# Second-layer router columns folded into the value projection of the attention stage, with its PSUM banks, semaphores and turn order reworked

A Trainium2 kernel in raw Bass, reviewed for correctness before it was run.

## The reference

~~~python
import numpy as np
import jax
import jax.numpy as jnp
def _softmax(x, axis=-1):
    return jax.nn.softmax(x, axis=axis)
def _gelu(x):
    return jax.nn.gelu(x, approximate=True)
def _silu(x):
    return jax.nn.silu(x)
def _sigmoid(x):
    return jax.nn.sigmoid(x)
def _layernorm(x, axis=-1, eps=1e-05):
    m = jnp.mean(x, axis=axis, keepdims=True)
    v = jnp.var(x, axis=axis, keepdims=True)
    return (x - m) / jnp.sqrt(v + eps)
def _scatter_add(tgt, idx, src, axis=0):
    return tgt.at[idx].add(src)
def _segment_sum(src, seg, n):
    return jax.ops.segment_sum(src, seg, n)
kernel_name = 'mk_macaron_d1_jaxref_r4_c71fda'
def setup_inputs(seed: int=0):
    np.random.seed(seed)
    _w = jnp.asarray
    def _L0_attn_setup():
        import jax, jax.numpy as jnp
        import numpy as np
        D_MODEL = 256
        key = jax.random.key(seed)
        kx, kq, kk, kv, ko = jax.random.split(key, 5)
        s = 1.0 / np.sqrt(D_MODEL)
        return {'x': jax.random.normal(kx, (4, 1024, D_MODEL), dtype=jnp.float32), 'W_q': jax.random.normal(kq, (D_MODEL, D_MODEL), dtype=jnp.float32) * s, 'W_k': jax.random.normal(kk, (D_MODEL, D_MODEL), dtype=jnp.float32) * s, 'W_v': jax.random.normal(kv, (D_MODEL, D_MODEL), dtype=jnp.float32) * s, 'W_o': jax.random.normal(ko, (D_MODEL, D_MODEL), dtype=jnp.float32) * s}
    _L0_attn_in = _L0_attn_setup()
    def _L0_ffn_setup():
        import jax, jax.numpy as jnp
        import numpy as np
        B, S, H, FF, E = (4, 1024, 256, 1024, 8)
        EPS = 1e-05
        key = jax.random.key(seed)
        ks = jax.random.split(key, 8)
        std = 0.02
        return {'x': jax.random.normal(ks[0], (B, S, H), jnp.float32), 'norm_weight': jnp.ones((H,), jnp.float32), 'router_w': jax.random.normal(ks[1], (E, H), jnp.float32) * std, 'router_b': jnp.zeros((E,), jnp.float32), 'fc1_w': jax.random.normal(ks[2], (E, FF, H), jnp.float32) * std, 'fc1_b': jnp.zeros((E, FF), jnp.float32), 'fc2_w': jax.random.normal(ks[3], (E, H, FF), jnp.float32) * std, 'fc2_b': jnp.zeros((E, H), jnp.float32)}
    _L0_ffn_in = _L0_ffn_setup()
    _d = {'L0_attn_x': _L0_attn_in['x'], 'L0_attn_W_q': _L0_attn_in['W_q'], 'L0_attn_W_k': _L0_attn_in['W_k'], 'L0_attn_W_v': _L0_attn_in['W_v'], 'L0_attn_W_o': _L0_attn_in['W_o'], 'L0_ffn_norm_weight': _L0_ffn_in['norm_weight'], 'L0_ffn_router_w': _L0_ffn_in['router_w'], 'L0_ffn_router_b': _L0_ffn_in['router_b'], 'L0_ffn_fc1_w': _L0_ffn_in['fc1_w'], 'L0_ffn_fc1_b': _L0_ffn_in['fc1_b'], 'L0_ffn_fc2_w': _L0_ffn_in['fc2_w'], 'L0_ffn_fc2_b': _L0_ffn_in['fc2_b']}
    _x0 = _d['L0_attn_x']
    _d['L0_attn_x'] = jax.random.normal(jax.random.fold_in(jax.random.key(seed), 1), (32, 512, 256), dtype=_x0.dtype)
    del _x0
    return _d
def reference(L0_attn_x, L0_attn_W_q, L0_attn_W_k, L0_attn_W_v, L0_attn_W_o, L0_ffn_norm_weight, L0_ffn_router_w, L0_ffn_router_b, L0_ffn_fc1_w, L0_ffn_fc1_b, L0_ffn_fc2_w, L0_ffn_fc2_b):
    def _L0_attn_ref(x, W_q, W_k, W_v, W_o):
        import jax, jax.numpy as jnp
        import numpy as np
        D_MODEL = 256
        B, T, D = x.shape
        q = jnp.einsum('btd,ed->bte', x, W_q)
        k = jnp.einsum('btd,ed->bte', x, W_k)
        v = jnp.einsum('btd,ed->bte', x, W_v)
        scale = 1.0 / jnp.sqrt(jnp.asarray(D, x.dtype))
        scores = jnp.einsum('bqd,bkd->bqk', q, k) * scale
        causal = jnp.tril(jnp.ones((T, T), dtype=bool))
        scores = jnp.where(causal, scores, -jnp.inf)
        att = jax.nn.softmax(scores, axis=-1)
        y = jnp.einsum('bqk,bkd->bqd', att, v)
        out = jnp.einsum('btd,ed->bte', y, W_o)
        return out
    def _L0_ffn_ref(x, norm_weight, router_w, router_b, fc1_w, fc1_b, fc2_w, fc2_b):
        import jax, jax.numpy as jnp
        import numpy as np
        B, S, H, FF, E = (4, 1024, 256, 1024, 8)
        EPS = 1e-05
        b, s, h = x.shape
        T = b * s
        e = router_w.shape[0]
        cap = T // e
        x_flat = x.reshape(T, h)
        xn = x_flat * jax.lax.rsqrt(jnp.mean(x_flat * x_flat, axis=-1, keepdims=True) + EPS) * norm_weight
        logits = xn @ router_w.T + router_b
        probs = jax.nn.softmax(logits, axis=-1)
        gates, idx = jax.lax.top_k(probs.T, cap)
        xe = xn[idx]
        hmid = jnp.einsum('ech,efh->ecf', xe, fc1_w) + fc1_b[:, None, :]
        hmid = jax.nn.gelu(hmid, approximate=False)
        ye = jnp.einsum('ecf,ehf->ech', hmid, fc2_w) + fc2_b[:, None, :]
        flat_idx = idx.reshape(-1)
        weighted = (ye * gates[..., None]).reshape(-1, h)
        out = jnp.zeros((T, h), x.dtype).at[flat_idx].add(weighted)
        gate_sums = jnp.zeros((T, 1), x.dtype).at[flat_idx].add(gates.reshape(-1, 1))
        out = out / jnp.maximum(gate_sums, 1e-09)
        return out.reshape(b, s, h)
    x = L0_attn_x
    x = x + 0.5 * _L0_ffn_ref(_layernorm(x, axis=-1), L0_ffn_norm_weight, L0_ffn_router_w, L0_ffn_router_b, L0_ffn_fc1_w, L0_ffn_fc1_b, L0_ffn_fc2_w, L0_ffn_fc2_b)
    x = x + _L0_attn_ref(_layernorm(x, axis=-1), L0_attn_W_q, L0_attn_W_k, L0_attn_W_v, L0_attn_W_o)
    x = x + 0.5 * _L0_ffn_ref(_layernorm(x, axis=-1), L0_ffn_norm_weight, L0_ffn_router_w, L0_ffn_router_b, L0_ffn_fc1_w, L0_ffn_fc1_b, L0_ffn_fc2_w, L0_ffn_fc2_b)
    return x
_drawn_inputs = setup_inputs
def setup_inputs(seed=0):
    import zlib
    import numpy as np
    out = dict(_drawn_inputs(seed))
    spreads = {'L0_ffn_norm_weight': (1.0, 0.2),
     'L0_ffn_router_b': (0.0, 0.525),
     'L0_ffn_fc1_b': (0.0, 0.276),
     'L0_ffn_fc2_b': (0.0, 0.1)}
    factors = {}
    for name, (base, spread) in spreads.items():
        noise = np.random.default_rng([zlib.crc32(name.encode()), seed]).standard_normal(out[name].shape)
        drawn = base * np.exp(spread * noise) if base else spread * noise
        out[name] = jnp.asarray(drawn.astype(out[name].dtype))
    for name, factor in factors.items():
        out[name] = (out[name] * factor).astype(out[name].dtype)
    return out
~~~

## The kernel before

This version passed the check below.

Parts that the change does not touch are left out, as marked.

~~~python
from contextlib import ExitStack
import concourse.bass as bass
from concourse import mybir
from concourse.alu_op_type import AluOpType as ALU
F32 = mybir.dt.float32
F16 = mybir.dt.float16
BF16 = mybir.dt.bfloat16
I32 = mybir.dt.int32
U32 = mybir.dt.uint32
U16 = mybir.dt.uint16
I16 = mybir.dt.int16
ACT = mybir.ActivationFunctionType
AX = mybir.AxisListType
class Steps:
    def __init__(self, engine, sem):
        self.engine, self.sem, self.n = engine, sem, 0
    def done(self, instruction):
        instruction.then_inc(self.sem, 1)
        self.n = self.n + 1
    def sync(self):
        self.engine.wait_ge(self.sem, self.n)
    def link(self, instruction):
# ... lines 23 to 27 left out
def macaron(nc, x, wq, wk, wv, wo, wo_t, norm_w, router_t, router_b, fc1_t, fc1_b, fc2_t, fc2_b, out):
    P = 128
    B, S, D = x.shape
    T = B * S
    NE, _, FF = fc1_t.shape
    CAP = T // NE
    NT = T // P
    KD = D // P
    KF = FF // P
    TG = S // P
    NG = T // S
    NC = CAP // S
    SLOTS = CAP // P
    FC1 = (2, 3, 7)
    EPS = 1e-5
    WS = 64.0
    HS = 16.0
    YS = WS * HS
    SCORE = 1.0 / (D ** 0.5 * WS)
    XS = 16.0
    BITS = 30
    ROUNDS = ((BITS - 16) // 2, 8)
    SEARCH = sum(ROUNDS)
    OPENS = (0, ROUNDS[0])
    UNITS = [4.0 ** (n - 1 - i) for n in ROUNDS for i in range(n)]
    KEYS = T * NE // P
    FOLD = 64
    KEEP = 4
    TURN = 8
    HF = 4
    PER = P // NE
    RING = 4
    WIDE = 8
    YS_RING = 4
    SOFT = (((0, 10), (10, 20), (20, 28), (28, 32)), ((0, 16), (16, 24), (24, 28), (28, 32)))
    SOON = (22, 30, 34)
    KEYED = NT // PER - 1
    LOWS = (8, 10, 11, 13)
# ... lines 66 to 68 left out
    x1_d = nc.dram_tensor("x1_d", [T, D], F32).ap()
    z_d = nc.dram_tensor("z_d", [T, D], F32).ap()
    gate_d = nc.dram_tensor("gate_d", [NE * T, 1], F32).ap()
# ... lines 72 to 74 left out
    with ctx:
        def sb(name, shape, dt, stack=ctx):
            return stack.enter_context(nc.sbuf_tensor(name, shape, dt))
        def sem(name):
            return ctx.enter_context(nc.semaphore(name))
# ... lines 80 to 109 left out
        rw = sb("rw", [P, KD, NE], F32)
        rws = sb("rws", [P, KD, NE], F32)
        rw_hl = sb("rw_hl", [P, KD, 2, NE], F16)
        lsum = sb("lsum", [P, 2, 2, TG, NE], F32)
        g_h = sb("g_h", [P, KD, D], F16)
        g_l = sb("g_l", [P, KD, D], F16)
        m_h = sb("m_h", [P, KD, D], F16)
        m_l = sb("m_l", [P, KD, D], F16)
        logits = sb("logits", [P, NT, NE], F32)
        mv = sb("mv", [P, RING, TG, 2], F32)
        halves = sb("halves", [P, 2, 2, TG, 4], F32)
        quarter = sb("quarter", [P, 2, TG], F32)
        bst = sb("bst", [P, RING, TG, 6], F32)
        nt = sb("nt", [P, 3, RING, TG], F32)
        zs = sb("zs", [P, WIDE + 2, TG], F32)
        r16 = sb("r16", [P, KD, 2, NE], F32)
        r16_hl = sb("r16_hl", [P, KD, 2, 2, NE], F16)
        rprod = sb("rprod", [P, TG, 2, NE], F32)
        zb = sb("zb", [P, RING, TG], F32)
        zall = sb("zall", [P, NT], F32)
        minus_x = sb("minus_x", [P, P], F16)
        rowv = sb("rowv", [P, 2, P], F32)
        bstx = sb("bstx", [P, TG, 6], F32)
        mvx = sb("mvx", [P, TG, 2], F32)
# ... lines 134 to 226 left out
        ps = [ctx.enter_context(nc.psum_tensor(f"ps{i}", [P, 2, 512], F32)) for i in range(4)]
# ... lines 228 to 264 left out
        s_o, s_x2 = sem("s_o"), sem("s_x2")
        s_u, s_uh, s_ul = sem("s_u"), sem("s_uh"), sem("s_ul")
        s_v, s_vh, s_vl = sem("s_v"), sem("s_vh"), sem("s_vl")
        s_zrh, s_zrl, s_zc = sem("s_zrh"), sem("s_zrl"), sem("s_zc")
        s_rr, s_rrd = sem("s_rr"), sem("s_rrd")
        s_lows = sem("s_lows")
        s_zrw, s_vrh, s_fin = sem("s_zrw"), sem("s_vrh"), sem("s_fin")
        s_rprod = sem("s_rprod")
        s_aux, s_trp = sem("s_aux"), sem("s_trp")
        s_mv2, s_scale2, s_z2 = sem("s_mv2"), sem("s_scale2"), sem("s_z2")
        def landed_rows(n):
            whole, layer = 16 * TG * (n // 2 + 1), n // (NC * NE)
            return whole - 16 * TG * (layer + 1) if n % 2 == 0 else whole
        def batch(layer, b):
# ... lines 279 to 282 left out
        LATE = 9
# ... lines 284 to 298 left out
        DEPTH = 6
        WARM = 20
        EARLY = 3
        FINAL = NC * NE
# ... lines 303 to 308 left out
        ENGINES = 5
# ... lines 310 to 313 left out
        def _(sp):
# ... lines 315 to 335 left out
            def ffn_loads(layer):
                N0, E0 = layer * NC * NE, layer * NE
                LAST = NC * NE
# ... lines 339 to 341 left out
                def w2_in(E):
                    wait(sp, s_w2, 4 * E)
                    wait(sp, s_b2, E)
                    sp.dma_start(w2_st[:, :, :], fc2_t[E - E0].rearrange("(k p) d -> p k d", p=P)).then_inc(s_w2d, 16)
                    sp.dma_start(b2_st[:, :], fc2_b[E - E0].rearrange("(a d) -> a d", a=1).broadcast_to([P, D])).then_inc(s_b2d, 16)
                def columns(n):
                    wait(sp, s_h, KF * (n - 1))
# ... lines 349 to 375 left out
            def x_in(c):
                wait(sp, s_x2, TG * (c - WIDE + 1))
                sp.dma_start(xa[:, c % WIDE, :, 0:D], group(x1_d, c)).then_inc(s_in[c % WIDE], 16)
            def turned_rows(z):
                sp.wait_ge(s_zrl, z + 1)
# ... lines 381 to 414 left out
        def _(pool):
# ... lines 416 to 484 left out
            def ffn_rows(layer, rows, acc):
                N0, E0 = layer * NC * NE, layer * NE
                LAST = NC * NE
                def gather(n, t0=0, t1=TG):
# ... lines 489 to 492 left out
                    for t in range(t0, t1):
                        k = TG * c + t
                        landed = s_first[t] if n == N0 else s_xe[n % 2]
                        pool.indirect_dma_start(xe[:, n % 2, t, :], None, rows,
                                                bass.IndirectOffsetOnAxis(ap=tok[:, E % 3, k:k + 1].bitcast(U32), axis=0)).then_inc(landed, 16)
                def weights(lo, hi):
                    if lo < hi:
                        last = N0 + (hi - 1) // TG
# ... lines 501 to 508 left out
                def scatter(n, t0=0, t1=TG):
                    E, c = divmod(n, NC)
                    for t in range(t0, t1):
# ... lines 512 to 515 left out
                        pool.indirect_dma_start(acc, bass.IndirectOffsetOnAxis(ap=tok[:, E % 3, k:k + 1].bitcast(U32), axis=0),
                                                scaled_rows(n)[:, t, :], None, compute_op=ALU.add).then_inc(s_sc[n % YS_RING], 16)
                def scatter_blocks(lo, hi):
                    if lo < hi:
                        pool.wait_ge(s_ys, TG * N0 + hi)
                        pool.sem_inc(s_passed[0], 1)
                    for block in range(lo, hi):
# ... lines 523 to 578 left out
            def row_low(z):
                pool.wait_ge(s_zrh, z + 1)
                pool.tensor_tensor(zr[:, :, 1, :], zz[:, z % 2], zr[:, :, 0, :], ALU.subtract).then_inc(s_zrl, 1)
            def first_factors(c):
                pool.wait_ge(s_mv, c + (NG // 2 + 1))
                wait(pool, s_z, c - 1)
                wait(pool, s_lge, c + (NG - WIDE + 1))
                row_factors(c % 2, 1, c % WIDE, sigma[:, c % WIDE:c % WIDE + 1, :]).then_inc(s_scale, 1)
            ffn_rows(0, xf, x1_d)
            def second_logits(n):
# ... lines 589 to 592 left out
                pool.tensor_tensor(logits[:, rows, :], logits[:, rows, :], rb[:, :].unsqueeze(1).broadcast_to([P, TG, NE]),
                                   ALU.add).then_inc(s_fin, 1)
            def att_turn(c):
                z, r = c - 1, c - 5
                if on(r):
                    pool.wait_ge(s_mv2, r + 1)
                    wait(pool, s_z2, r - 1)
                    wait(pool, s_fin, r - 1)
                    row_factors(2 + r % 2, 1, WIDE + r % 2).then_inc(s_scale2, 1)
                    second_logits(r)
# ... lines 603 to 614 left out
        def _(act):
            steps = Steps(act, s_act)
            def copy(dst, src, **kw):
                return act.activation(dst, src, ACT.Copy, **kw)
            act.wait_ge(s_small, 16 * 4)
            steps.link(copy(nws[:, :], nw[:, :], scale=WS))
            for k in range(KD):
                last = copy(rws[:, k, :], rw[:, k, :], scale=nws[:, k:k + 1])
            last.then_inc(s_split, 1)
            def attention_weights(n, k):
                act.wait_ge(s_gm, KD * (n + 1))
                copy((g_h, m_h)[n][:, k, :], bank(4 + n)[:, k * D:(k + 1) * D], scale=WS).then_inc(s_gmh, 1)
            def high(g, k):
                act.wait_ge(s_tp, KD * g + (k + 1))
                if k == 0:
                    wait(act, s_lg, g - 2)
                copy(zt_h[:, g % 3, k, :], ps[g % 2][:, k, :], scale=XS).then_inc(s_th, 1)
            def low(g, k):
                act.wait_ge(s_rem, KD * g + (k + 1))
                copy(zt_l[:, g % 3, k, :], ps[g % 2][:, k, :], scale=XS).then_inc(s_tl, 1)
            def exponents(layer, b):
                act.wait_ge(s_soft, batch(layer, b))
# ... lines 637 to 645 left out
            def route(layer):
# ... lines 647 to 650 left out
                for i in range(SEARCH):
# ... lines 652 to 660 left out
                    with nc.allow_low_precision(reason="sums of signs up to 1024 are exact in float16"):
                        act.activation(junk_a[:, :], key, ACT.Sign, bias=at[:, 2:3], scale=-1.0, accum_out=signs[:, 2:3]).then_inc(s_signs, 1)
                    if layer == 0 and 6 <= i < 6 + 2 * KD:
                        attention_weights((i - 6) // KD, (i - 6) % KD)
                    if i == 2:
                        copy(flat(p_r[:, :, :]), flat(ps[0][:, :, :])).then_inc(s_prr, 1)
            def rows(dst, src, at, zat, part):
                for t in part:
                    last = act.activation(dst[:, t, :], src[:, t, 0:D], ACT.Identity, bias=zb[:, at, t:t + 1], scale=zs[:, zat, t:t + 1])
                return last
            def z_rows(z, half):
                if half == 0:
                    act.wait_ge(s_scale, z + (NG // 2 + 1))
                    wait(act, s_zrl, z - 1)
                    rows(zz[:, z % 2], xa[:, z % WIDE], z % 2, z % WIDE, (0, 1))
                else:
                    rows(zz[:, z % 2], xa[:, z % WIDE], z % 2, z % WIDE, (2, 3)).then_inc(s_z, 1)
            def z_high(z):
                act.wait_ge(s_z, z + 1)
                wait(act, s_zc, 16 * TG * z)
                copy(zr[:, :, 0, :], zz[:, z % 2]).then_inc(s_zrh, 1)
            def ffn(layer):
                N0, E0 = layer * NC * NE, layer * NE
                LAST = NC * NE
                def rows_hi(n):
# ... lines 686 to 688 left out
                    for t in range(TG):
                        if layer == 1 and n == N0:
                            act.wait_ge(s_first[t], 16 * (layer + 1))
                        if layer == 1:
                            copy(xs[:, t, 0, :], xe[:, n % 2, t, :]).then_inc(s_xsh, 1)
                        else:
                            act.wait_ge(s_zbx, n + 2 if n > 0 else 2 * t // TG + 1)
                            act.activation(xs[:, t, 0, :], xe[:, n % 2, t, :], ACT.Identity, bias=zbx[:, n % 2, t:t + 1],
                                           scale=zsx[:, n % 2, t:t + 1]).then_inc(s_xsh, 1)
                def gelu(n, f):
                    e = n // NC - E0
# ... lines 700 to 703 left out
                    act.activation(hf[:, f % HF, :], bank(FC1[f % 3]), ACT.Gelu, bias=b1[:, e, f:f + 1],
                                   scale=1.0 / WS).then_inc(s_gelu, 1)
                    act.wait_ge(s_gelu, KF * n + f + 1)
                    copy(hid_h[:, n % 2, f, :], hf[:, f % HF, :], scale=HS).then_inc(s_hh, 1)
                def w1_hi(E, k):
                    if k == 0:
                        act.wait_ge(s_w1d, 16 * (E + 1))
                        wait(act, s_h, KF * NC * (E - 1))
                    copy(w1_h[:, E % 2, k, :], w1_st[:, k, :], scale=nws[:, k:k + 1]).then_inc(s_w1h, 1)
                def w2_hi(E, h):
                    if h == 0:
                        act.wait_ge(s_w2d, 16 * (E + 1))
                        wait(act, s_y, TG * NC * (E - 1))
                    part = slice(h * KF // 4, (h + 1) * KF // 4)
                    copy(w2_h[:, E % 2, part, :], w2_st[:, part, :], scale=WS).then_inc(s_w2h, 1)
                def y_out(n, t):
                    E, c = divmod(n, NC)
# ... lines 721 to 724 left out
                    act.wait_ge(s_yb, TG * n + t + 1)
                    copy(scaled_rows(n)[:, t, :], yb[:, n % 2, t, :], scale=weight[:, E % 3, k:k + 1]).then_inc(s_ys, 1)
                act.activation(warm[:, :], nws[:, 0:1], ACT.Gelu)
                for k in range(KD):
# ... lines 729 to 760 left out
            ffn(0)
            def hi_half(ready, n, dst, done, k):
                act.wait_ge(ready, KD * n + (k + 1))
                copy(dst[:, k, :], bank(4 + k)).then_inc(done, 1)
            def v_hi(n, h):
                act.wait_ge(s_v, KD * n + (h + 1))
                copy(v_h[:, n % 2, 2 * h:2 * h + 2, 0:D], bank(4 + h).rearrange("p (t d) -> p t d", d=D)).then_inc(s_vh, 1)
            def v_router_hi(n):
                act.wait_ge(s_rprod, n + 1)
                wait(act, s_o, TG * (n - 1))
                copy(v_h[:, n % 2, :, D:D + NE], rprod[:, :, 1, :]).then_inc(s_vrh, 1)
            def pth(a, q):
                act.wait_ge(s_ptp, TG * a + (q + 1))
                wait(act, s_o, TG * a + (q - 1))
                copy(pt_h[:, q % 2, 0:P * (q + 1)], bank(6 + q % 2)[:, 0:P * (q + 1)]).then_inc(s_pth, 1)
            def att_turn(c):
                z, f, a, r = c - 1, c - 3, c - 4, c - 5
                def exponent(q):
                    act.wait_ge(s_max, TG * a + (q + 1))
                    wait(act, s_ptp, TG * (a - 1) + (q + 1))
                    if q == 0:
                        wait(act, s_x2, TG * (a - 1))
                    act.activation(pr[:, q, 0:P * (q + 1)], bank(q)[:, 0:P * (q + 1)], ACT.Exp,
                                   bias=nbias[:, q:q + 1], scale=SCORE, accum_out=rsum[:, a % 2, q:q + 1]).then_inc(s_prob, 1)
                if on(a):
                    v_router_hi(a)
                    exponent(0)
                    exponent(1)
                    exponent(2)
                    pth(a, 0)
                    pth(a, 1)
                    exponent(3)
# ... lines 793 to 801 left out
                    hi_half(s_u, f, u_h, s_uh, 1)
                if c - 1 in SOON:
                    exponents(1, SOON.index(c - 1))
                if on(a):
                    pth(a, 2)
                    pth(a, 3)
                if on(z):
                    z_rows(z, 1)
                if on(f) and c > EARLY:
                    v_hi(f, 0)
                if on(z):
                    z_high(z)
                if on(r):
                    act.wait_ge(s_scale2, r + 1)
                    wait(act, s_zst[r % 2], 16 * (r // 2))
                    rows(z2[:, r % 2], x2[:, r % 2], 2 + r % 2, WIDE + r % 2, (0, 1))
# ... lines 818 to 827 left out
        def _(dve):
# ... lines 829 to 835 left out
            link(dve.tensor_scalar(same_one[:, :], apart[:, :], 0.0, None, ALU.is_equal))
            link(dve.tensor_scalar(same_two[:, :], same_one[:, :], 2.0, None, ALU.mult))
            link(dve.tensor_scalar(same_neg[:, :], same_one[:, :], -1.0, None, ALU.mult))
            def attention_weights(n, k):
                dve.wait_ge(s_gmh, KD * (n + 1))
                lo, hi = ((g_l, g_h), (m_l, m_h))[n]
                dve.scalar_tensor_tensor(lo[:, k, :], bank(4 + n)[:, k * D:(k + 1) * D], WS, hi[:, k, :],
                                         ALU.mult, ALU.subtract).then_inc(s_lows, 1)
            def router_columns(step):
                dve.wait_ge(s_rr, step)
                if step == 1:
                    for k in range(KD):
                        link(dve.scalar_tensor_tensor(r16[:, k, 0, :], bank(4)[:, 0:NE], -1.0 / D, rws[:, k, :], ALU.mult, ALU.add))
# ... lines 849 to 851 left out
                    last = dve.tensor_copy(wo_r[:, :, :], bank(0)[:, NE:NE + KD * NE].rearrange("p (k e) -> p k e", k=KD))
                else:
                    last = dve.tensor_copy(r16[:, :, 1, :], bank(0)[:, 4 * NE:4 * NE + KD * NE].rearrange("p (k e) -> p k e", k=KD))
                last.then_inc(s_rrd, 1)
            def router_halves():
                dve.wait_ge(s_rrd, 3)
                link(dve.tensor_copy(r16_hl[:, :, 0], r16[:, :, :, :]))
                dve.tensor_tensor(r16_hl[:, :, 1], r16[:, :, :, :], r16_hl[:, :, 0], ALU.subtract)
            def stats(src, turn):
                for t in range(TG):
                    steps.done(dve.bn_stats(bst[:, turn, t, :], src[:, t, 0:D]))
                steps.sync()
                dve.sem_inc(s_passed[1], 1)
                for t in range(TG):
                    last = dve.bn_aggr(mv[:, turn, t, :], bst[:, turn, t, :])
                return last
            def pair_logits(w):
                dve.wait_ge(s_lg, 2 * w + 2)
                wait(dve, s_lge, 2 * w - 2)
                dve.wait_ge(s_scale, w + 1)
                halves = ps[3 - w % 2][:, :, 0:2 * TG * NE].rearrange("p v (t half e) -> p v t e half", half=2, e=NE)
# ... lines 873 to 875 left out
                dve.scalar_tensor_tensor(logits[:, 2 * w * TG:2 * (w + 1) * TG, :], lsum[:, w % 2].rearrange("p v t e -> p (v t) e"), 1.0 / (WS * XS),
                                         zall[:, 2 * w * TG:2 * (w + 1) * TG].unsqueeze(2).broadcast_to([P, 2 * TG, NE]),
                                         ALU.mult, ALU.mult).then_inc(s_lge, 2)
            def row_of(k, part):
                return rowv[:, k, part].unsqueeze(2).broadcast_to([P, part.stop - part.start, NE])
            def shares_from(layer, b):
                part = tiles_of(layer, b)
                now = logits[:, part, :]
                dve.wait_ge(s_lge, NG * layer + SOFT[layer][b][1])
                if layer == 0:
                    link(dve.tensor_tensor(now, now, rb[:, :].unsqueeze(1).broadcast_to([P, part.stop - part.start, NE]), ALU.add))
                else:
                    dve.wait_ge(s_fin, SOFT[layer][b][1])
                link(dve.tensor_reduce(rowv[:, 0, part], now, AX.X, ALU.max))
                dve.tensor_tensor(now, now, row_of(0, part), ALU.subtract).then_inc(s_soft, 1)
            def shares(layer, b):
                part = tiles_of(layer, b)
# ... lines 893 to 916 left out
            def route(layer):
# ... lines 918 to 933 left out
                for part in range(2):
                    ranked = top[:, :].bitcast(I16) if part == 0 else key_low[:, :]
                    for i in range(ROUNDS[part]):
                        at = ahead_of[:, rounds, :] if i == 0 else cand[:, :]
                        for j in range(2):
                            for h in range(2):
                                half = slice(h * KEYS // 2, (h + 1) * KEYS // 2)
                                dve.tensor_scalar(masks[:, j, half], ranked[:, half], at[:, j:j + 1], None, ALU.is_ge).then_inc(s_cnt, 1)
                        final = i == ROUNDS[part] - 1
                        if final:
# ... lines 944 to 1002 left out
            def choice_4(layer):
                steps.done(dve.tensor_reduce(n_above[:, rest], above[:, rest, :], AX.X, ALU.add))
                steps.done(dve.memset(prev[:, 1:2], 0.0))
                link(dve.tensor_copy(prev[:, 2:NE], scan[:, 1:NE - 1, P - 1]))
                dve.tensor_tensor(n_equal[:, rest], scan[:, rest, P - 1], prev[:, rest], ALU.subtract).then_inc(s_aux, 1)
            def choice_5(layer):
                wait_tr(layer, 3)
# ... lines 1010 to 1062 left out
            def first_stats(c):
                dve.wait_ge(s_in[c % WIDE], 16 * (NG // WIDE + c // WIDE + 1))
                wait(dve, s_scale, c + (NG // 2 - 1))
                stats(xa[:, c % WIDE], c % 2).then_inc(s_mv, 1)
            def ffn(layer):
                N0, E0 = layer * NC * NE, layer * NE
                LAST = NC * NE
# ... lines 1070 to 1087 left out
                def rows_lo(n, t0=0, t1=TG):
# ... lines 1089 to 1093 left out
                    for t in range(t0, t1):
                        dve.wait_ge(s_xsh, TG * n + t + 1)
                        dve.tensor_tensor(xs[:, t, 1, :], xe[:, n % 2, t, :], xs[:, t, 0, :], ALU.subtract).then_inc(s_xsl, 1)
                def hidden_lo(n, f):
                    dve.wait_ge(s_hh, KF * n + f + 1)
                    dve.scalar_tensor_tensor(hid_l[:, n % 2, f, :], hf[:, f % HF, :], HS, hid_h[:, n % 2, f, :],
                                             ALU.mult, ALU.subtract).then_inc(s_hl, 1)
                def w1_lo(E, k):
                    dve.wait_ge(s_w1h, KD * E + k + 1)
                    dve.scalar_tensor_tensor(w1_l[:, E % 2, k, :], w1_st[:, k, :], nws[:, k:k + 1], w1_h[:, E % 2, k, :],
                                             ALU.mult, ALU.subtract).then_inc(s_w1, 1)
                def b2_rows(E):
                    dve.wait_ge(s_b2d, 16 * (E + 1))
# ... lines 1107 to 1113 left out
                def w2_lo(E, h):
                    dve.wait_ge(s_w2h, 4 * E + h + 1)
                    part = slice(h * KF // 4, (h + 1) * KF // 4)
                    dve.scalar_tensor_tensor(flat(w2_l[:, E % 2, part, :]), flat(w2_st[:, part, :]), WS, flat(w2_h[:, E % 2, part, :]),
                                             ALU.mult, ALU.subtract).then_inc(s_w2, 1)
                def first_turns(m, t):
                    if (m, t) == (0, 1):
# ... lines 1121 to 1204 left out
            route(0)
            ffn(0)
            def lo_half(ready, n, dst, hi, done, k):
                dve.wait_ge(ready, KD * n + (k + 1))
                dve.tensor_tensor(dst[:, k, :], bank(4 + k), hi[:, k, :], ALU.subtract).then_inc(done, 1)
            def v_lo(n, h):
                dve.wait_ge(s_vh, KD * n + (h + 1))
                part = slice(2 * h, 2 * h + 2)
                dve.tensor_tensor(v_l[:, n % 2, part, 0:D], bank(4 + h).rearrange("p (t d) -> p t d", d=D), v_h[:, n % 2, part, 0:D],
                                  ALU.subtract).then_inc(s_vl, 1)
            def router_sums(n):
                halves = bank(7)[:, 0:4 * TG * NE].rearrange("p (t half two e) -> p t half two e", half=2, two=2, e=NE)
                dve.wait_ge(s_zrw, n + 1)
                wait(dve, s_lge, n + NG)
                dve.tensor_reduce(rprod[:, :, :, :], halves.rearrange("p t half two e -> p t two e half"), AX.X, ALU.add).then_inc(s_rprod, 1)
            def router_products(n):
                dve.wait_ge(s_rprod, n + 1)
                dve.wait_ge(s_scale, n + (NG // 2 + 1))
                dve.wait_ge(s_vrh, n + 1)
                dve.scalar_tensor_tensor(xa[:, n % WIDE, :, D:D + NE], rprod[:, :, 0, :], 1.0 / WS,
                                         sigma[:, n % WIDE, :].unsqueeze(2).broadcast_to([P, TG, NE]), ALU.mult, ALU.mult)
                dve.tensor_tensor(v_l[:, n % 2, :, D:D + NE], rprod[:, :, 1, :], v_h[:, n % 2, :, D:D + NE], ALU.subtract).then_inc(s_lge, 1)
            def ptl(a, q):
                dve.wait_ge(s_pth, TG * a + (q + 1))
                dve.tensor_tensor(pt_l[:, q % 2, 0:P * (q + 1)], bank(6 + q % 2)[:, 0:P * (q + 1)],
                                  pt_h[:, q % 2, 0:P * (q + 1)], ALU.subtract).then_inc(s_ptl, 1)
            def residual(a, q, v, ring):
                if q == 0:
                    wait(dve, s_z2, a - 1)
                    wait(dve, s_x2st[v], 16 * (a // 2))
                    wait(dve, s_fin, a - 1)
                    dve.wait_ge(s_lge, NG + a + 1)
                    dve.wait_ge(s_prob, TG * (a + 1))
                    link(dve.tensor_scalar(rinv[:, :], rsum[:, v, :], WS, None, ALU.mult))
                    link(dve.reciprocal(rinv[:, :], rinv[:, :]))
                dve.wait_ge(s_o, TG * a + (q + 1))
                dve.scalar_tensor_tensor(x2[:, v, q, :], bank(q)[:, 0:D + NE], rinv[:, q:q + 1], xa[:, ring, q, :],
                                         ALU.mult, ALU.add).then_inc(s_x2, 1)
            def att_turn(c):
# ... lines 1244 to 1246 left out
                    dve.wait_ge(s_s, TG * a + (q + 1))
                    if q == 0:
                        wait(dve, s_prob, TG * a)
                    link(dve.tensor_reduce(nmax[:, q:q + 1], bank(q)[:, 0:P * (q + 1)], AX.X, ALU.max, negate=True))
                    dve.tensor_scalar(nbias[:, q:q + 1], nmax[:, q:q + 1], SCORE, None, ALU.mult).then_inc(s_max, 1)
                if on(a):
                    router_sums(a)
                    biases(0)
                    biases(1)
                    router_products(a)
                    biases(2)
                    biases(3)
                    ptl(a, 0)
                    ptl(a, 1)
                if on(r):
                    dve.wait_ge(s_x2, TG * (r + 1))
# ... lines 1263 to 1267 left out
                    lo_half(s_uh, f, u_l, u_h, s_ul, 0)
                    lo_half(s_uh, f, u_l, u_h, s_ul, 1)
                if on(a):
                    residual(a, 0, v, ring)
                    ptl(a, 2)
                    ptl(a, 3)
                    residual(a, 1, v, ring)
                if on(f):
                    v_lo(f, 0)
                if on(c) and c > EARLY:
                    first_stats(c)
                if on(a):
                    residual(a, 2, v, ring)
                if on(f):
                    v_lo(f, 1)
                if on(a):
                    residual(a, 3, v, ring)
                if c in SOON:
                    shares_from(1, SOON.index(c))
                if c - 2 in SOON:
                    shares(1, SOON.index(c - 2))
            for c in range(EARLY, NG + DEPTH):
                att_turn(c)
# ... lines 1291 to 1294 left out
        def _(pe):
            def split3(dst, lhs, rhs, first=True, last=True):
                (lh, ll), (rh, rl) = lhs, rhs
                pe.matmul(dst, lh, rh, start=first, stop=False)
# ... lines 1299 to 1308 left out
            def router_columns(step):
# ... lines 1310 to 1325 left out
                last.then_inc(s_rr, 1)
            def logit_products(b, hi, lo):
                for t in range(TG):
                    for k in range(KD):
# ... lines 1330 to 1342 left out
            def remainder(g, k):
                pe.wait_ge(s_th, KD * g + (k + 1))
                pe.matmul(ps[g % 2][:, k, :], minus_x[:, :], zt_h[:, g % 3, k, :], start=False, stop=True, skip_group_check=True).then_inc(s_rem, 1)
            def lg(g, v):
                pe.wait_ge(s_tl, KD * (g + 1))
                wait(pe, s_lge, (g // 2 - 1) * 2)
                logit_products(6 - g // 2 % 2 * 2 + v, zt_h[:, g % 3], zt_l[:, g % 3]).then_inc(s_lg, 1)
            router_columns(1)
# ... lines 1351 to 1359 left out
            def route(layer):
# ... lines 1361 to 1373 left out
                for i in range(SEARCH):
# ... lines 1375 to 1392 left out
                    pe.wait_ge(s_signs, SEARCH * layer + i + 1)
                    pe.matmul(bank(7)[:, 0:3], same_neg[:, :], signs[:, :], start=False, stop=True).then_inc(s_tot, 1)
                    if layer == 0 and i == 2 + 2 * KD:
                        pe.wait_ge(s_prr, 1)
# ... lines 1397 to 1407 left out
                pe.matmul(bank(0)[:, 0:1], ones_h[:, :], tally[:, 0:1], start=True, stop=False)
                pe.matmul(bank(0)[:, 0:1], before_h[:, :], tally[:, 1:2], start=False, stop=True).then_inc(s_trp, 1)
                pe.wait_ge(s_aux, 4 * layer + 2)
                pe.matmul(bank(0)[:, NE:NE + 1], before_h[:, :], tally[:, 2:3], start=True, stop=True).then_inc(s_trp, 1)
            def other_limits(layer):
                pe.wait_ge(s_aux, 4 * layer + 3)
                pe.matmul(bank(0)[:, 1:NE], ones[:, :], per_expert[:, 1, 1:NE], start=True, stop=False)
                pe.matmul(bank(0)[:, 1:NE], before[:, :], per_expert[:, 2, 1:NE], start=False, stop=True).then_inc(s_trp, 1)
            def other_places(layer):
                pe.wait_ge(s_aux, 4 * layer + 4)
                pe.matmul(bank(0)[:, NE + 1:2 * NE], before[:, :], per_expert[:, 6, 1:NE], start=True, stop=True).then_inc(s_trp, 1)
            def ffn(layer):
                N0, E0 = layer * NC * NE, layer * NE
                LAST = NC * NE
                def fc1(n, f):
                    E = n // NC
# ... lines 1424 to 1432 left out
                def fc2(n, t):
                    E = n // NC
# ... lines 1435 to 1483 left out
            def scores(a, v, q):
                if q == 0:
                    pe.wait_ge(s_ul, KD * (a + 1))
                wait(pe, s_x2, TG * (a - 1) + q + 1)
                dst = bank(q)[:, 0:P * (q + 1)]
                for k in range(KD):
                    cols = slice(q * P, (q + 1) * P)
                    split3(dst, (u_h[:, k, cols], u_l[:, k, cols]),
                           (zc[:, v, 0, k, 0:P * (q + 1)], zc[:, v, 1, k, 0:P * (q + 1)]), k == 0, False)
                pe.matmul(bank(q)[:, P * q:P * (q + 1)], ident_b[:, :], causal[:, :], start=False, stop=True).then_inc(s_s, 1)
            def pt(a, q):
                pe.wait_ge(s_prob, TG * a + (q + 1))
                wait(pe, s_ptl, TG * a + (q - 1))
                if q == 1:
                    wait(pe, s_lge, a + (NG + 1))
                for k in range(q + 1):
                    last = pe.transpose(bank(6 + q % 2)[:, k * P:(k + 1) * P], pr[:, q, k * P:(k + 1) * P], ident[:, :])
                last.then_inc(s_ptp, 1)
            def values(a, q):
                pe.wait_ge(s_ptl, TG * a + q + 1)
                if q == 0:
                    pe.wait_ge(s_vl, KD * (a + 1))
                    pe.wait_ge(s_lge, NG + a + 1)
                for k in range(q + 1):
                    cols = slice(k * P, (k + 1) * P)
                    last = split3(bank(q)[:, 0:D + NE], (pt_h[:, q % 2, cols], pt_l[:, q % 2, cols]), (v_h[:, a % 2, k, :], v_l[:, a % 2, k, :]),
                                  k == 0, k == q)
                last.then_inc(s_o, 1)
            def u_part(f, m):
                pe.wait_ge(s_zc, 16 * TG * (f + 1))
                wait(pe, s_vl, KD * (f - 1) + (m + 1))
                if f == 0:
                    pe.wait_ge(s_yb, TG * FINAL - 1 + m)
                for k in range(KD):
                    last = split3(ps[2][:, m, :], (g_h[:, k, m * P:(m + 1) * P], g_l[:, k, m * P:(m + 1) * P]),
                                  (zc[:, f % 3, 0, k, :], zc[:, f % 3, 1, k, :]), k == 0, k == KD - 1)
                last.then_inc(s_u, 1)
            def router_products(f):
                for t in range(TG):
                    for k in range(KD):
                        for half, upto in ((0, 4), (1, 2)) if k == 0 else ((1, 2), (0, 4)):
                            last = pe.matmul(bank(7)[:, 4 * t * NE:(4 * t + upto) * NE], zc[:, f % 3, half, k, t * P:(t + 1) * P],
                                             r16_hl[:, k, 0:upto // 2].rearrange("p half two e -> p (half two e)"),
                                             start=(k == 0 and half == 0), stop=(k == KD - 1 and half == 0), skip_group_check=True)
                last.then_inc(s_zrw, 1)
            def v_part(f, h):
                pe.wait_ge(s_ul, KD * f + (h + 1))
                for t in (2 * h, 2 * h + 1):
                    for k in range(KD):
                        cols = slice(t * P, (t + 1) * P)
                        last = split3(ps[2][:, h, (t % 2) * D:(t % 2 + 1) * D], (zc[:, f % 3, 0, k, cols], zc[:, f % 3, 1, k, cols]),
                                      (m_h[:, k, :], m_l[:, k, :]), k == 0, k == KD - 1)
                last.then_inc(s_v, 1)
            def att_turn(c):
                f, a = c - 3, c - 4
                if on(a):
                    for q in range(TG):
# ... lines 1541 to 1553 left out
                    pt(a, 2)
                    pt(a, 3)
                if on(f):
                    v_part(f, 0)
                if on(a):
                    values(a, 2)
                if on(f):
                    v_part(f, 1)
                if on(a):
                    values(a, 3)
                if on(f):
                    wait(pe, s_ptl, TG * (a + 1))
                    router_products(f)
            for c in range(EARLY, NG + DEPTH):
                att_turn(c)
            route(1)
            ffn(1)
            stage_end(pe, 1)
def kernel(L0_attn_x, L0_attn_W_q, L0_attn_W_k, L0_attn_W_v, L0_attn_W_o, L0_ffn_norm_weight, L0_ffn_router_w,
# ... lines 1573 to 1595 left out
    args = {n: nc.dram_tensor(n, a.shape, mybir.dt.from_np(a.dtype), kind="ExternalInput").ap() for n, a in arrays.items()}
    out = nc.dram_tensor("out", arrays["x"].shape, F32, kind="ExternalOutput").ap()
# ... lines 1598 to 1601 left out
~~~

## The change

The second router's products with the normalised rows become 2·NE extra columns of the value weights `m_h`/`m_l`, so one split-precision matmul group per row tile yields V, the router part that passes through attention, and the router part for the residual. Each row tile now takes a bank of `ps[2]` to itself, and the two halves of `v_part` take turns on both banks. The separate router matmuls on bank 7, their `rprod` sums, three semaphores and several waits go away. `v_hi`/`v_lo` move all columns in one pass, and the turns of ScalarE, VectorE and TensorE are reordered to hide the new hand-over.

~~~diff
--- before.py
+++ after.py
@@ -112,20 +112,18 @@
         rw_hl = sb("rw_hl", [P, KD, 2, NE], F16)
         lsum = sb("lsum", [P, 2, 2, TG, NE], F32)
         g_h = sb("g_h", [P, KD, D], F16)
         g_l = sb("g_l", [P, KD, D], F16)
-        m_h = sb("m_h", [P, KD, D], F16)
-        m_l = sb("m_l", [P, KD, D], F16)
+        m_h = sb("m_h", [P, KD, D + 2 * NE], F16)
+        m_l = sb("m_l", [P, KD, D + 2 * NE], F16)
         logits = sb("logits", [P, NT, NE], F32)
         mv = sb("mv", [P, RING, TG, 2], F32)
         halves = sb("halves", [P, 2, 2, TG, 4], F32)
         quarter = sb("quarter", [P, 2, TG], F32)
         bst = sb("bst", [P, RING, TG, 6], F32)
         nt = sb("nt", [P, 3, RING, TG], F32)
         zs = sb("zs", [P, WIDE + 2, TG], F32)
         r16 = sb("r16", [P, KD, 2, NE], F32)
-        r16_hl = sb("r16_hl", [P, KD, 2, 2, NE], F16)
-        rprod = sb("rprod", [P, TG, 2, NE], F32)
         zb = sb("zb", [P, RING, TG], F32)
         zall = sb("zall", [P, NT], F32)
         minus_x = sb("minus_x", [P, P], F16)
         rowv = sb("rowv", [P, 2, P], F32)
@@ -267,10 +265,9 @@
         s_v, s_vh, s_vl = sem("s_v"), sem("s_vh"), sem("s_vl")
         s_zrh, s_zrl, s_zc = sem("s_zrh"), sem("s_zrl"), sem("s_zc")
         s_rr, s_rrd = sem("s_rr"), sem("s_rrd")
         s_lows = sem("s_lows")
-        s_zrw, s_vrh, s_fin = sem("s_zrw"), sem("s_vrh"), sem("s_fin")
-        s_rprod = sem("s_rprod")
+        s_fin = sem("s_fin")
         s_aux, s_trp = sem("s_aux"), sem("s_trp")
         s_mv2, s_scale2, s_z2 = sem("s_mv2"), sem("s_scale2"), sem("s_z2")
         def landed_rows(n):
             whole, layer = 16 * TG * (n // 2 + 1), n // (NC * NE)
@@ -622,9 +619,9 @@
                 last = copy(rws[:, k, :], rw[:, k, :], scale=nws[:, k:k + 1])
             last.then_inc(s_split, 1)
             def attention_weights(n, k):
                 act.wait_ge(s_gm, KD * (n + 1))
-                copy((g_h, m_h)[n][:, k, :], bank(4 + n)[:, k * D:(k + 1) * D], scale=WS).then_inc(s_gmh, 1)
+                copy((g_h, m_h)[n][:, k, 0:D], bank(4 + n)[:, k * D:(k + 1) * D], scale=WS).then_inc(s_gmh, 1)
             def high(g, k):
                 act.wait_ge(s_tp, KD * g + (k + 1))
                 if k == 0:
                     wait(act, s_lg, g - 2)
@@ -763,13 +760,9 @@
                 act.wait_ge(ready, KD * n + (k + 1))
                 copy(dst[:, k, :], bank(4 + k)).then_inc(done, 1)
             def v_hi(n, h):
                 act.wait_ge(s_v, KD * n + (h + 1))
-                copy(v_h[:, n % 2, 2 * h:2 * h + 2, 0:D], bank(4 + h).rearrange("p (t d) -> p t d", d=D)).then_inc(s_vh, 1)
-            def v_router_hi(n):
-                act.wait_ge(s_rprod, n + 1)
-                wait(act, s_o, TG * (n - 1))
-                copy(v_h[:, n % 2, :, D:D + NE], rprod[:, :, 1, :]).then_inc(s_vrh, 1)
+                copy(v_h[:, n % 2, 2 * h:2 * h + 2, :], ps[2][:, :, 0:D + NE]).then_inc(s_vh, 1)
             def pth(a, q):
                 act.wait_ge(s_ptp, TG * a + (q + 1))
                 wait(act, s_o, TG * a + (q - 1))
                 copy(pt_h[:, q % 2, 0:P * (q + 1)], bank(6 + q % 2)[:, 0:P * (q + 1)]).then_inc(s_pth, 1)
@@ -782,9 +775,8 @@
                         wait(act, s_x2, TG * (a - 1))
                     act.activation(pr[:, q, 0:P * (q + 1)], bank(q)[:, 0:P * (q + 1)], ACT.Exp,
                                    bias=nbias[:, q:q + 1], scale=SCORE, accum_out=rsum[:, a % 2, q:q + 1]).then_inc(s_prob, 1)
                 if on(a):
-                    v_router_hi(a)
                     exponent(0)
                     exponent(1)
                     exponent(2)
                     pth(a, 0)
@@ -804,12 +796,12 @@
                     exponents(1, SOON.index(c - 1))
                 if on(a):
                     pth(a, 2)
                     pth(a, 3)
+                if on(f) and c > EARLY:
+                    v_hi(f, 0)
                 if on(z):
                     z_rows(z, 1)
-                if on(f) and c > EARLY:
-                    v_hi(f, 0)
                 if on(z):
                     z_high(z)
                 if on(r):
                     act.wait_ge(s_scale2, r + 1)
@@ -838,9 +830,9 @@
             link(dve.tensor_scalar(same_neg[:, :], same_one[:, :], -1.0, None, ALU.mult))
             def attention_weights(n, k):
                 dve.wait_ge(s_gmh, KD * (n + 1))
                 lo, hi = ((g_l, g_h), (m_l, m_h))[n]
-                dve.scalar_tensor_tensor(lo[:, k, :], bank(4 + n)[:, k * D:(k + 1) * D], WS, hi[:, k, :],
+                dve.scalar_tensor_tensor(lo[:, k, 0:D], bank(4 + n)[:, k * D:(k + 1) * D], WS, hi[:, k, 0:D],
                                          ALU.mult, ALU.subtract).then_inc(s_lows, 1)
             def router_columns(step):
                 dve.wait_ge(s_rr, step)
                 if step == 1:
@@ -854,10 +846,12 @@
                     last = dve.tensor_copy(r16[:, :, 1, :], bank(0)[:, 4 * NE:4 * NE + KD * NE].rearrange("p (k e) -> p k e", k=KD))
                 last.then_inc(s_rrd, 1)
             def router_halves():
                 dve.wait_ge(s_rrd, 3)
-                link(dve.tensor_copy(r16_hl[:, :, 0], r16[:, :, :, :]))
-                dve.tensor_tensor(r16_hl[:, :, 1], r16[:, :, :, :], r16_hl[:, :, 0], ALU.subtract)
+                for part in range(2):
+                    cols = slice(D + part * NE, D + (part + 1) * NE)
+                    link(dve.tensor_copy(m_h[:, :, cols], r16[:, :, 1 - part, :]))
+                    dve.tensor_tensor(m_l[:, :, cols], r16[:, :, 1 - part, :], m_h[:, :, cols], ALU.subtract)
             def stats(src, turn):
                 for t in range(TG):
                     steps.done(dve.bn_stats(bst[:, turn, t, :], src[:, t, 0:D]))
                 steps.sync()
@@ -1207,24 +1201,16 @@
             def lo_half(ready, n, dst, hi, done, k):
                 dve.wait_ge(ready, KD * n + (k + 1))
                 dve.tensor_tensor(dst[:, k, :], bank(4 + k), hi[:, k, :], ALU.subtract).then_inc(done, 1)
             def v_lo(n, h):
+                part = slice(2 * h, 2 * h + 2)
                 dve.wait_ge(s_vh, KD * n + (h + 1))
-                part = slice(2 * h, 2 * h + 2)
-                dve.tensor_tensor(v_l[:, n % 2, part, 0:D], bank(4 + h).rearrange("p (t d) -> p t d", d=D), v_h[:, n % 2, part, 0:D],
-                                  ALU.subtract).then_inc(s_vl, 1)
-            def router_sums(n):
-                halves = bank(7)[:, 0:4 * TG * NE].rearrange("p (t half two e) -> p t half two e", half=2, two=2, e=NE)
-                dve.wait_ge(s_zrw, n + 1)
-                wait(dve, s_lge, n + NG)
-                dve.tensor_reduce(rprod[:, :, :, :], halves.rearrange("p t half two e -> p t two e half"), AX.X, ALU.add).then_inc(s_rprod, 1)
-            def router_products(n):
-                dve.wait_ge(s_rprod, n + 1)
                 dve.wait_ge(s_scale, n + (NG // 2 + 1))
-                dve.wait_ge(s_vrh, n + 1)
-                dve.scalar_tensor_tensor(xa[:, n % WIDE, :, D:D + NE], rprod[:, :, 0, :], 1.0 / WS,
-                                         sigma[:, n % WIDE, :].unsqueeze(2).broadcast_to([P, TG, NE]), ALU.mult, ALU.mult)
-                dve.tensor_tensor(v_l[:, n % 2, :, D:D + NE], rprod[:, :, 1, :], v_h[:, n % 2, :, D:D + NE], ALU.subtract).then_inc(s_lge, 1)
+                last = dve.scalar_tensor_tensor(xa[:, n % WIDE, part, D:D + NE], ps[2][:, :, D + NE:D + 2 * NE], 1.0 / WS,
+                                                sigma[:, n % WIDE, part].unsqueeze(2).broadcast_to([P, 2, NE]), ALU.mult, ALU.mult)
+                if h == 1:
+                    last.then_inc(s_lge, 1)
+                dve.tensor_tensor(v_l[:, n % 2, part, :], ps[2][:, :, 0:D + NE], v_h[:, n % 2, part, :], ALU.subtract).then_inc(s_vl, 1)
             def ptl(a, q):
                 dve.wait_ge(s_pth, TG * a + (q + 1))
                 dve.tensor_tensor(pt_l[:, q % 2, 0:P * (q + 1)], bank(6 + q % 2)[:, 0:P * (q + 1)],
                                   pt_h[:, q % 2, 0:P * (q + 1)], ALU.subtract).then_inc(s_ptl, 1)
@@ -1249,12 +1235,10 @@
                         wait(dve, s_prob, TG * a)
                     link(dve.tensor_reduce(nmax[:, q:q + 1], bank(q)[:, 0:P * (q + 1)], AX.X, ALU.max, negate=True))
                     dve.tensor_scalar(nbias[:, q:q + 1], nmax[:, q:q + 1], SCORE, None, ALU.mult).then_inc(s_max, 1)
                 if on(a):
-                    router_sums(a)
                     biases(0)
                     biases(1)
-                    router_products(a)
                     biases(2)
                     biases(3)
                     ptl(a, 0)
                     ptl(a, 1)
@@ -1270,19 +1254,19 @@
                 if on(a):
                     residual(a, 0, v, ring)
                     ptl(a, 2)
                     ptl(a, 3)
-                    residual(a, 1, v, ring)
                 if on(f):
                     v_lo(f, 0)
+                if on(a):
+                    residual(a, 1, v, ring)
                 if on(c) and c > EARLY:
                     first_stats(c)
                 if on(a):
                     residual(a, 2, v, ring)
+                    residual(a, 3, v, ring)
                 if on(f):
                     v_lo(f, 1)
-                if on(a):
-                    residual(a, 3, v, ring)
                 if c in SOON:
                     shares_from(1, SOON.index(c))
                 if c - 2 in SOON:
                     shares(1, SOON.index(c - 2))
@@ -1493,46 +1477,38 @@
                 pe.matmul(bank(q)[:, P * q:P * (q + 1)], ident_b[:, :], causal[:, :], start=False, stop=True).then_inc(s_s, 1)
             def pt(a, q):
                 pe.wait_ge(s_prob, TG * a + (q + 1))
                 wait(pe, s_ptl, TG * a + (q - 1))
-                if q == 1:
-                    wait(pe, s_lge, a + (NG + 1))
                 for k in range(q + 1):
                     last = pe.transpose(bank(6 + q % 2)[:, k * P:(k + 1) * P], pr[:, q, k * P:(k + 1) * P], ident[:, :])
                 last.then_inc(s_ptp, 1)
             def values(a, q):
                 pe.wait_ge(s_ptl, TG * a + q + 1)
                 if q == 0:
                     pe.wait_ge(s_vl, KD * (a + 1))
-                    pe.wait_ge(s_lge, NG + a + 1)
                 for k in range(q + 1):
                     cols = slice(k * P, (k + 1) * P)
                     last = split3(bank(q)[:, 0:D + NE], (pt_h[:, q % 2, cols], pt_l[:, q % 2, cols]), (v_h[:, a % 2, k, :], v_l[:, a % 2, k, :]),
                                   k == 0, k == q)
                 last.then_inc(s_o, 1)
             def u_part(f, m):
                 pe.wait_ge(s_zc, 16 * TG * (f + 1))
-                wait(pe, s_vl, KD * (f - 1) + (m + 1))
+                wait(pe, s_vl, KD * f)
                 if f == 0:
                     pe.wait_ge(s_yb, TG * FINAL - 1 + m)
                 for k in range(KD):
                     last = split3(ps[2][:, m, :], (g_h[:, k, m * P:(m + 1) * P], g_l[:, k, m * P:(m + 1) * P]),
                                   (zc[:, f % 3, 0, k, :], zc[:, f % 3, 1, k, :]), k == 0, k == KD - 1)
                 last.then_inc(s_u, 1)
-            def router_products(f):
-                for t in range(TG):
-                    for k in range(KD):
-                        for half, upto in ((0, 4), (1, 2)) if k == 0 else ((1, 2), (0, 4)):
-                            last = pe.matmul(bank(7)[:, 4 * t * NE:(4 * t + upto) * NE], zc[:, f % 3, half, k, t * P:(t + 1) * P],
-                                             r16_hl[:, k, 0:upto // 2].rearrange("p half two e -> p (half two e)"),
-                                             start=(k == 0 and half == 0), stop=(k == KD - 1 and half == 0), skip_group_check=True)
-                last.then_inc(s_zrw, 1)
             def v_part(f, h):
-                pe.wait_ge(s_ul, KD * f + (h + 1))
+                if h == 0:
+                    pe.wait_ge(s_ul, KD * (f + 1))
+                else:
+                    pe.wait_ge(s_vl, KD * f + 1)
                 for t in (2 * h, 2 * h + 1):
                     for k in range(KD):
                         cols = slice(t * P, (t + 1) * P)
-                        last = split3(ps[2][:, h, (t % 2) * D:(t % 2 + 1) * D], (zc[:, f % 3, 0, k, cols], zc[:, f % 3, 1, k, cols]),
+                        last = split3(ps[2][:, t % 2, 0:D + 2 * NE], (zc[:, f % 3, 0, k, cols], zc[:, f % 3, 1, k, cols]),
                                       (m_h[:, k, :], m_l[:, k, :]), k == 0, k == KD - 1)
                 last.then_inc(s_v, 1)
             def att_turn(c):
                 f, a = c - 3, c - 4
@@ -1556,15 +1532,11 @@
                 if on(f):
                     v_part(f, 0)
                 if on(a):
                     values(a, 2)
+                    values(a, 3)
                 if on(f):
                     v_part(f, 1)
-                if on(a):
-                    values(a, 3)
-                if on(f):
-                    wait(pe, s_ptl, TG * (a + 1))
-                    router_products(f)
             for c in range(EARLY, NG + DEPTH):
                 att_turn(c)
             route(1)
             ffn(1)
~~~

## The check

The check is the build for the chip, then a run in the instruction-level simulator with its race detector on. The run must end, and the outputs must be finite and agree with the reference within bounds. The ways it can end:

A. it passes
B. a data race: two accesses to the same memory (SBUF, PSUM or DRAM) that nothing orders, a PSUM bank conflict among them
C. a semaphore race: a wait that different increments can meet, or an increment or clear that is not ordered with a wait and can change what the wait sees
D. deadlock or hang: instructions wait on each other for ever, whether the build finds the cycle, the simulator stops, or the run times out
E. NaN or inf turns up in an output or on the way
F. wrong values: finite, but they differ from the reference by more than the check allows
G. a read of memory that was never written or still holds another tile's data, or an access out of bounds
H. the build refuses the kernel: no space, an operand or instruction that the hardware rules do not allow, or a check of the builder such as low-precision accumulation
I. the chip stops the program with an error

## The review, before the run

**PSUM banks 4 and 5 (`ps[2]`).** This carries the most risk, because both banks now serve u, the first V half and the second V half in turn.
- u to V half 0: `v_part(f, 0)` writes both banks, so it waits `pe.wait_ge(s_ul, KD * (f + 1))`. With KD = 2 that means both `lo_half` reads are done. Each of those waited on `s_uh`, so the ScalarE reads are done too.
- V half 0 to half 1: `pe.wait_ge(s_vl, KD * f + 1)` is met only by `v_lo(f, 0)`. Its `s_vl` sits on the last of its two bank reads, and it waited on `s_vh`.
- V half 1 to the next u: `wait(pe, s_vl, KD * f)` needs both `v_lo` of f-1. The old per-bank count would be too weak now, and it was changed.
- ScalarE and VectorE never share these banks. `v_hi(f, 1)` needs `s_v` from `v_part(f, 1)`, which follows `v_lo(f, 0)`.
- Each group is 272 fp32 columns in one bank, with one open group per bank. The bank-wide clear of `first_mm`, stated in the Trainium skill's PSUM page, does no harm.

**Banks 6 and 7.** The `s_lge` wait in `pt` for q = 1 is gone, and so is the router's use of bank 7. For a ≥ 1, `wait(pe, s_ptl, TG * a + (q - 1))` covers the last reader. For a = 0 and q ≤ 1 that wait is empty, but `s_prob` ≥ q+1 implies ScalarE has passed its `gelu` reads. Through `s_max`, VectorE has passed its earlier work as well.

**Column mapping.** `r16[:, :, 1 - part, :]` puts set 1 at D..D+NE and set 0 at D+NE..D+2NE. `v_h`/`v_l` take 0:D+NE, formerly `rprod[..., 1, :]`. `xa` takes the last NE columns, formerly `rprod[..., 0, :]`, with the same 1/WS and sigma. Tiles 0,1 then 2,3 map to `t % 2`, matching `part`.

**`m_h`, `m_l`.** In `m_h`, ScalarE writes 0:D and VectorE writes the tail, so the bytes are disjoint. The last `m_l` write carries no increment. `v_part(0, 0)` waits on `s_ul` from a later VectorE instruction, which orders it. The `link` between the copy and the subtract covers the same-engine read after write.

**`v_h`, `v_l` ring of two.** The old `s_o` wait went with `v_router_hi`. `values(n-2)` precedes `v_part(n, 0)` on TensorE, so `s_v` orders the overwrite. `values` now relies on `s_vl` ≥ 2(a+1), which covers all 264 columns.

**`s_lge`, sigma, `xa`.** There is one increment per n, on the h = 1 product, so the count after n is still NG+n+1. `residual` waits for that value before reading the router columns of `xa`. `first_factors(c)` waits NG+c-7 before reusing sigma's slot, which is the product for c-8. The x loads write only 0:D.

**Deadlock, turn c.**
- VectorE runs `ptl(a,2)`, `ptl(a,3)`, `v_lo(f,0)`, `residual(a,1..3)`, `v_lo(f,1)`.
- TensorE runs `v_part(f,0)`, `values(a,2)`, `values(a,3)`, `v_part(f,1)`.
- Both `values` need only `s_ptl` up to 4a+4, signalled before `v_lo(f,0)`. `v_part(f,1)` needs `v_lo(f,0)`, which needs `v_hi(f,0)` right after `pth(a,3)`. No cycle appears.
- `u_part(f)` needs `v_lo(f-1,1)` from the previous turn.

**Least trusted place.** At c = EARLY the first `v_hi(0, 0)` sits in unseen lines. `v_part(0, 0)` now needs both u halves, so a `v_hi` before the second `hi_half` would hang. That placement would be odd, since TensorE makes both u halves first.

**Numerics and build.** The same three split products remain and accumulate in one group, a change of rounding size. Two-bank reads already occur (`flat(ps[0][:, :, :])`). SBUF use falls: 128 bytes are added per partition and 384 removed.

A 86%, B 4%, C 1%, D 4%, E 0.5%, F 2.5%, G 1%, H 1%, I 0%

Forecast: A

## The result

The version passed the check. It also gave the right result on a Trainium2 chip.

## Why

The change makes `ps[2]` (banks 4 and 5) carry u, then the first V half, then the second V half, within each turn. Each of the three hand-overs has a wait of the right size.

**u to first V half.** `v_part(f, 0)` now writes tiles 0 and 1 to both banks through `ps[2][:, t % 2, 0:D + 2 * NE]`. Its wait is `pe.wait_ge(s_ul, KD * (f + 1))`, and KD is 2, so both `lo_half` reads of u(f) have ended. The old count, `KD * f + 1` for h = 0, would have let tile 1 overwrite bank 5 while the second `lo_half` could still be reading it (not run).

**First to second V half.** `v_part(f, 1)` waits `pe.wait_ge(s_vl, KD * f + 1)`. The increment sits on the last of the two bank reads in `v_lo(f, 0)`, after the product that fills `xa`. That `v_lo` also waited for `s_vh`, so the ScalarE read is over. Had `s_vl` sat on the first of the two reads, the subtract would not have been covered (not run).

**Second V half to the next u.** `wait(pe, s_vl, KD * f)` asks for both `v_lo` of f-1. The old `KD * (f - 1) + (m + 1)` was right while bank 4 held only half 0. For m = 0 it would now ask for 2f-1, and that wait alone would not hold u back while `v_lo(f-1, 1)` still reads bank 4 (not run). Whether an earlier TensorE wait in the turn would have covered it depends on where `u_part` is called, in lines left out.

**Turn order.** On TensorE the order is `v_part(f, 0)`, `values(a, 2)`, `values(a, 3)`, `v_part(f, 1)`. On VectorE it is `ptl(a, 3)`, `v_lo(f, 0)`, the residuals 1 to 3, `v_lo(f, 1)`. `v_part(f, 1)` waits for `v_lo(f, 0)`, which waits for `v_hi(f, 0)`, which waits for `v_part(f, 0)`, earlier on TensorE. `residual(a, 3)` waits for `values(a, 3)`, which also stands before `v_part(f, 1)`. If `v_lo(f, 0)` stood after `residual(a, 3)` and `v_part(f, 1)` before `values(a, 3)`, TensorE and VectorE would wait on each other (not run).

**Removed waits.** Router products no longer use bank 7, so the `s_lge` wait in `pt` had nothing left to guard. `values` drops its `s_lge` wait because `v_lo` now writes all D + NE columns of `v_l` under `s_vl`. The `s_o` wait of `v_router_hi` is replaced by order: `values(f-2)` comes before `v_part(f, 0)` on TensorE, and `v_hi` waits for that product's `s_v`.

**Counts of `s_lge`.** Only h = 1 increments, so product n still brings it to NG + n + 1. `residual`, `shares_from` and `first_factors` keep their thresholds.

**Numbers.** `router_halves` puts `r16[:, :, 1, :]` at D and `r16[:, :, 0, :]` at D + NE, which are the slices that `v_l` and `xa` take. Swapping them would send the residual's router part through attention, giving finite but wrong logits (not run). The same three split products are formed. Now they are summed in PSUM, where a VectorE reduction had joined two column sets before.

**Not settled.** No run with any of these waits removed is shown. The first turn's `v_hi(0, 0)`, the calls of `u_part`, `values(a, 0)` and `values(a, 1)`, and the body of `link` are in lines left out. The pass shows that they fit, but not by what margin. Whether the new version is faster is not shown.

## On a chip

The Trainium skill's PSUM page says the hardware does not arbitrate two engines touching one bank and quadrant together, raises an error, and near the edge of the overlap can return wrong data without one. Here the version also gave the right result on a Trainium2 chip, so no sign of such a collision showed in that run. The ordering by semaphores in the printed code is what the argument for other runs rests on.

## The review in hindsight

The forecast was right. The deciding step was taking banks 4 and 5 as one resource shared by u and both V halves, and checking each hand-over as a count: "With KD = 2 that means both `lo_half` reads are done", then `KD * f + 1`, then `KD * f`. It also asked what the main removed waits used to guard and found what now covers them: `s_vl` for the tail of `v_l`, TensorE's program order plus `s_v` for the `s_o` wait.

The deadlock check placed both engines' instructions in order before saying who needs whom, which is the form that could have found a cycle.

The place it trusted least was the first turn, where `v_hi(0, 0)` stands in lines left out. It said what placement would hang, and the pass shows that this placement does not occur. No real flaw stands out.

## What to carry to other kernels

When a change makes one buffer serve a new set of pieces, redo the count of every wait around it: a threshold that was right per bank can be too weak once each piece spans both banks. For each wait that is removed, name the access it guarded and the line that orders it now. When a producer gains a wait on a consumer in the same turn, write out the program order of every engine on the path between them and check that everything the consumer needs stands before that wait.
